# A change to a kernel

A Trainium2 kernel in raw Bass. Each change is traced through the code before it is run; then its result is given, and at the end why.

## The inputs

The reference program's inputs, by name, type and shape:

~~~text
x: float32 [32, 64, 256]
ctx_2048: float32 [32, 64, 256]
mask_1xSxS2_ff0: float32 [1, 64, 64]
L0_attn_Wq: float32 [256, 256]
L0_attn_Wk: float32 [256, 128]
L0_attn_Wv: float32 [256, 128]
L0_attn_Wo: float32 [256, 256]
L0_attn_lam_q1: float32 [8]
L0_attn_lam_k1: float32 [8]
L0_attn_lam_q2: float32 [8]
L0_attn_lam_k2: float32 [8]
L0_attn_g: float32 [16]
L0_xattn_W: float32 [64, 64]
L0_ffn_select_weight: float32 [8, 256, 8]
L0_ffn_select_mean_diff: float32 [8, 256]
L0_ffn_imp_center: float32 [8]
L0_ffn_imp_slope: float32 [8]
L0_ffn_lora_update: float32 [8, 256, 8]
L0_ffn_lora_degen: float32 [8, 256, 8]
L0_ffn_bias_w: float32 [8, 256]
L0_ffn_debias_w: float32 [8, 256]
L1_attn_A_log: float32 [32]
L1_attn_D: float32 [32]
L1_attn_B_w: float32 [64, 256]
L1_attn_B_b: float32 [64]
L1_attn_C_w: float32 [64, 256]
L1_attn_C_b: float32 [64]
L1_attn_dt_w: float32 [32, 256]
L1_attn_dt_b: float32 [32]
L1_attn_out_w: float32 [256, 256]
L1_attn_out_b: float32 [256]
L1_xattn_Wq: float32 [256, 2048]
L1_xattn_bq: float32 [2048]
L1_xattn_Wk: float32 [256, 512]
L1_xattn_bk: float32 [512]
L1_xattn_Wv: float32 [256, 512]
L1_xattn_bv: float32 [512]
L1_xattn_Wo: float32 [2048, 256]
L1_xattn_qn_w: float32 [128]
L1_xattn_kn_w: float32 [128]
L1_ffn_Wg: float32 [8, 256, 256]
L1_ffn_Wu: float32 [8, 256, 256]
L1_ffn_Wd: float32 [8, 256, 256]
L1_ffn_Ga: float32 [2, 256, 64]
L1_ffn_Gb: float32 [2, 64, 256]
L1_ffn_Ua: float32 [2, 256, 64]
L1_ffn_Ub: float32 [2, 64, 256]
L1_ffn_Da: float32 [2, 256, 64]
L1_ffn_Db: float32 [2, 64, 256]
L1_ffn_Wr: float32 [256, 8]
L1_ffn_temperature: float32 [1]
~~~

## The kernel

This version passes the check below. Parts that the changes do not touch are left out, as marked.

~~~python
import math
from contextlib import ExitStack
import numpy as np
import concourse.bass as bass
from concourse import mybir
F32 = mybir.dt.float32
F32R = mybir.dt.float32r
BF16 = mybir.dt.bfloat16
ALU = mybir.AluOpType
ACT = mybir.ActivationFunctionType
AX = mybir.AxisListType
P = 128
BATCH, SEQ, E = 32, 64, 256
TILES = BATCH * SEQ // P
PAIRS = TILES // 2
KC = E // P
# ... lines 17 to 20 left out
class Core:
    def __init__(self, nc, ctx, dram):
        self.nc, self.ctx, self.dram = nc, ctx, dram
        self.psum = ctx.enter_context(nc.psum_tensor("psum", [P, 8, 512], F32))
        self.x = self.sb("x", [P, TILES, E])
        self.row_stats = self.sb("row_stats", [P, TILES, 6])
        self.ident = self.sb("ident", [P, P])
        self.semaphores = []
    def sb(self, name, shape, dtype=F32):
        return self.ctx.enter_context(self.nc.sbuf_tensor(name, shape, dtype))
    def sem(self, name):
        self.semaphores.append(self.nc.alloc_semaphore(name=name))
        return self.semaphores[-1]
# ... lines 34 to 44 left out
        sb = lambda name, shape: scope.enter_context(nc.sbuf_tensor(f"{stage}_{name}", shape, F32))
        self.core = core
# ... lines 47 to 72 left out
    def normalise(self, out, t):
        return self.core.nc.vector.tensor_scalar(
            out, self.core.x[:, t, :], self.mean[:, bass.ts(t, 1)], self.rstd[:, bass.ts(t, 1)],
            ALU.subtract, ALU.mult)
# ... lines 77 to 82 left out
    stats_done = core.sem("first_stats_done")
# ... lines 84 to 107 left out
D_DV = 2 * D_HD
LAMBDA_INIT = 0.8 - 0.6 * math.exp(-0.3 * 12)
RMS_EPS = 1e-6
def differential_attention(core):
    nc, dram, ps, ident = core.nc, core.dram, core.psum, core.ident
    with ExitStack() as scope:
        sb = lambda name, shape, dt=F32: scope.enter_context(nc.sbuf_tensor(f"da_{name}", shape, dt))
        sem = lambda name: core.sem(f"da_{name}")
        ln = RowNorm(core, "da", scope)
# ... lines 117 to 127 left out
        xn, xT = sb("xn", [P, E]), sb("xT", [P, E])
# ... lines 129 to 141 left out
        loaded = sem("loaded")
        consts_set, lam_ready, lam_dots, lam_exps, wo_scaled, lam_steps = (
            sem(n) for n in ("consts_set", "lam_ready", "lam_dots", "lam_exps", "wo_scaled", "lam_steps"))
        xn_ready, xT_psum, xT_ready, projected, v_kept, rot_parts, rot_ready, values_ready, keys_ready = (
            sem(n) for n in ("xn_ready", "xT_psum", "xT_ready", "projected", "v_kept", "rot_parts", "rot_ready", "values_ready", "keys_ready"))
        scored, top_raw, top_ready, shifted, exp_done, probsT_psum, probsT_ready = (
            core.sems("da_" + n, 2) for n in ("scored", "top_raw", "top_ready", "shifted", "exp_done", "probsT_psum", "probsT_ready"))
        heads_psum, headsT_ready, heads_rows, inv_ready, inv_lam, parts_ready, attn_ready, squares_ready, square_sums = (
            sem(n) for n in ("heads_psum", "headsT_ready", "heads_rows", "inv_ready", "inv_lam", "parts_ready", "attn_ready", "squares_ready", "square_sums"))
        rms_logs, rms_ready, scaled_ready, attnT_psum, attnT_ready, out_psum, x_ready, stats_done = (
            sem(n) for n in ("rms_logs", "rms_ready", "scaled_ready", "attnT_psum", "attnT_ready", "out_psum", "x_ready", "stats_done"))
        LOADS = 9 * 16
        block = scope.enter_context(nc.Block())
        def pipeline(eng, turn):
            first, last = 1, TILES - 3
            for t in range(-3, first):
                turn(t, lambda k: 0 <= k < TILES)
            with eng.Fori(first, last) as t:
                turn(t, lambda k: True)
            for t in range(last, TILES + 1):
                turn(t, lambda k: 0 <= k < TILES)
        def started(t, first):
            return not isinstance(t, int) or t >= first
# ... lines 165 to 180 left out
            def turn(t, valid):
                if valid(t):
                    pool.wait_ge(v_kept, t + 1)
                    if started(t, 1):
                        pool.wait_ge(heads_psum, 2 * t)
                    if started(t, -1) and valid(t + 1):
                        pool.wait_ge(keys_ready, t + 2)
                    for half in range(2):
                        rows = slice(64 * half, 64 * half + 64)
                        done = nc.gpsimd.tensor_copy(values[rows, :, :, half * 17:half * 17 + D_DV],
                                                     kept[rows, t].rearrange("p b (h d) -> p b h d", d=D_DV))
                    done.then_inc(values_ready, 1)
                if valid(t + 2):
                    pool.wait_ge(rot_ready, t + 3)
                    if valid(t):
                        pool.wait_ge(values_ready, t + 1)
                    nc.gpsimd.tensor_tensor(
                        keys[:], rot[:, None, 2 * P:3 * P].to_broadcast([P, D_HEADS, P]),
                        head_mask[:, :, None].to_broadcast([P, D_HEADS, P]), ALU.mult).then_inc(keys_ready, 1)
# ... lines 200 to 247 left out
        def _(dve):
# ... lines 249 to 263 left out
            by_head = lambda a: a.rearrange("p (h d) -> p h d", d=D_DV)
            scores = [ps[:, 2 + 2 * r:4 + 2 * r, :].rearrange("p b (h s) -> p (b h) s", s=SEQ) for r in range(2)]
            heads = ps[:, 6:8, :].rearrange("p r (g c) -> p r g c", c=64)
            sums = [heads[:, r, :, 0:34].rearrange("p g (h d) -> p g h d", d=17)[:, :, :, D_DV] for r in range(2)]
# ... lines 268 to 424 left out
PARTS = 3
# ... lines 426 to 428 left out
RING = 3
V_COLS = 32
SELU_SCALE, SELU_ALPHA = 1.0507009873554805, 1.6732632423543772
def feature_attention(core):
    nc, dram, ps, ident = core.nc, core.dram, core.psum, core.ident
    with ExitStack() as scope:
        sb = lambda name, shape, dt=F32: scope.enter_context(nc.sbuf_tensor(f"fa_{name}", shape, dt))
        sem = lambda name: core.sem(f"fa_{name}")
        ln = RowNorm(core, "fa", scope)
        ident_bf = sb("ident_bf", [P, P], BF16)
        w_out = sb("w_out", [P, P])
        rows = sb("rows", [P, E])
# ... lines 441 to 458 left out
        loaded, padded, consts_set, cleared_values, scaled_rstd = (sem(n) for n in ("loaded", "padded", "consts_set", "cleared_values", "scaled_rstd"))
# ... lines 460 to 465 left out
        scored, exp_done, mixed_done, mixedT_ready, mixed_rows, inv_ready, mixed_ready = (
            sem(n) for n in ("scored", "exp_done", "mixed_done", "mixedT_ready", "mixed_rows", "inv_ready", "mixed_ready"))
        mixed_turned, mixed_c_ready, projected, channels_read = (sem(n) for n in ("mixed_turned", "mixed_c_ready", "projected", "channels_read"))
        exp_below_ready, selu_parts, selu_ready, selu_sum, x_ready, stats_done = (
            sem(n) for n in ("exp_below_ready", "selu_parts", "selu_ready", "selu_sum", "x_ready", "stats_done"))
        LOADS, STORES = 2 * PARTS * 16, 2 * PARTS * 16
        block = scope.enter_context(nc.Block())
        def pipeline(eng, turn):
            first, last = 1, TILES - RING
            exists = lambda k: 0 <= k < TILES
            for t in range(-RING, first):
                turn(t, lambda d: (t + d) % RING, lambda d: (t + d) // RING, exists)
            with eng.Fori(0, (last - first) // RING) as i:
                for r in range(RING):
                    turn(RING * i + (first + r), lambda d: (first + r + d) % RING, lambda d: i + (first + r + d) // RING, lambda k: True)
            for t in range(last, TILES + 1):
                turn(t, lambda d: (t + d) % RING, lambda d: (t + d) // RING, exists)
        assert (TILES - RING - 1) % RING == 0
        def started(t, first):
            return not isinstance(t, int) or t >= first
# ... lines 486 to 512 left out
            def turn(t, ring, rounds, valid):
                if valid(t + 3):
                    if started(t, 0):
                        sp.wait_ge(values_psum, t + 1)
                    load_context(t + 3, ring(3))
                if valid(t):
                    max_to_stack(t, ring(0), 1)
                if valid(t + 2):
                    load(t, ring(2), rounds(2))
                if valid(t + 3):
                    store(t, ring(3))
                if valid(t + 1):
                    max_to_stack(t + 1, ring(1), 0)
# ... lines 526 to 548 left out
            def turn(t, ring, rounds, valid):
                if valid(t + 3) and started(t, -2):
                    dve.wait_ge(split_done, t + 3)
                    ln.normalise(rows[:], t + 3).then_inc(rows_ready, 1)
                for b in range(2):
                    for g in range(4):
                        if valid(t + 1):
                            maximum(t + 1, b, 2 * g)
                            maximum(t + 1, b, 2 * g + 1)
                        if g == 1 and b == 0 and valid(t - 1):
                            divide(t - 1, 1)
                        if g == 1 and b == 1 and valid(t):
                            divide(t, 0)
                if valid(t - 1):
                    dve.wait_ge(x_ready, t)
                    nc.vector.bn_stats(core.row_stats[:, t - 1, :], core.x[:, t - 1, :]).then_inc(stats_done, 1)
# ... lines 565 to 668 left out
            def turn(t, ring, rounds, valid):
                if valid(t + 3):
                    split(t + 3, ring(3))
                if valid(t + 1):
                    split_max(t + 1, 0)
                if valid(t - 1):
                    pool.wait_ge(selu_ready, t)
                    nc.gpsimd.tensor_tensor(selu[:], above[:], negative[:], ALU.add).then_inc(selu_sum, 1)
                    pool.wait_ge(selu_sum, t)
                    nc.gpsimd.tensor_tensor(core.x[:, t - 1, :], core.x[:, t - 1, :], selu[:], ALU.add).then_inc(x_ready, 1)
                if valid(t + 1):
                    split_max(t + 1, 1)
# ... lines 681 to 785 left out
F_N, F_S, F_H = 8, 8, 8
# ... lines 787 to 790 left out
WIDE = 4
EXP_LIMIT = 87.0
def selected_update(core):
    nc, dram, ps, ident = core.nc, core.dram, core.psum, core.ident
    with ExitStack() as scope:
        sb = lambda name, shape, dt=F32: scope.enter_context(nc.sbuf_tensor(f"ff_{name}", shape, dt))
        sem = lambda name: core.sem(f"ff_{name}")
        ln = RowNorm(core, "ff", scope)
# ... lines 799 to 801 left out
        center, slope, first = sb("center", [P, F_N]), sb("slope", [P, F_N]), sb("first", [P, F_N])
        ones = sb("ones", [P, P])
        shift_parts, shift = sb("shift_parts", [P, KC, F_IN]), sb("shift", [P, F_IN])
        xn, xT = sb("xn", [P, WIDE, E]), sb("xT", [P, WIDE, E])
# ... lines 806 to 812 left out
        loaded, zeroed, shift_step, shift_psum, shift_ready = (sem(n) for n in ("loaded", "zeroed", "shift_step", "shift_psum", "shift_ready"))
        xn_ready, xT_psum, xT_ready, projected, proj_ready = (sem(n) for n in ("xn_ready", "xT_psum", "xT_ready", "projected", "proj_ready"))
        squares_ready, gate_step, z_ready, gate_exp, hot_ready = (sem(n) for n in ("squares_ready", "gate_step", "z_ready", "gate_exp", "hot_ready"))
        chosen_ready, bias_ready, turned, chosenT_ready, moved_ready, back, x_ready, stats_done = (
            sem(n) for n in ("chosen_ready", "bias_ready", "turned", "chosenT_ready", "moved_ready", "back", "x_ready", "stats_done"))
        LOADS = 6 * 16
# ... lines 819 to 856 left out
        def _(dve):
            ln.on_vector(dve)
            nc.vector.memset(ones[:], 1.0).then_inc(shift_step, 1)
            dve.wait_ge(loaded, LOADS)
            for c in range(KC):
                mean = w_in[:, c, F_MEAN:F_MEAN + F_N]
                nc.vector.tensor_tensor(by_update(shift_parts[:, c, 0:F_SEL], F_S), by_update(w_in[:, c, 0:F_SEL], F_S),
                                        mean[:, :, None].to_broadcast([P, F_N, F_S]), ALU.mult).then_inc(shift_step, 1)
                nc.vector.scalar_tensor_tensor(shift_parts[:, c, F_MEAN:F_MEAN + F_N], mean, 0.5, mean, ALU.mult, ALU.mult).then_inc(shift_step, 1)
                nc.vector.tensor_tensor(by_update(shift_parts[:, c, F_UPD_AT:], F_H), by_update(w_in[:, c, F_UPD_AT:], F_H),
                                        debias[:, c, :, None].to_broadcast([P, F_N, F_H]), ALU.mult).then_inc(shift_step, 1)
            dve.wait_ge(ln.ready, 1)
            dve.wait_ge(shift_ready, 1)
            with dve.Fori(0, TILES // WIDE) as i:
                for u in range(WIDE):
                    ln.normalise(xn[:, u], WIDE * i + u).then_inc(xn_ready, 1)
                for u in range(WIDE):
                    t = WIDE * i + u
                    dve.wait_ge(projected, t + 1)
                    nc.vector.tensor_tensor(proj[:, t, :], ps[:, WIDE + u, 0:F_IN], shift[:], ALU.subtract).then_inc(proj_ready, 1)
            across = lambda a: a[:, :, None].to_broadcast([P, TILES, F_N])
            every = lambda a: a[:, None, :].to_broadcast([P, TILES, F_N])
            nc.vector.tensor_tensor(length[:], ln.rstd[:], ln.rstd[:], ALU.mult).then_inc(gate_step, 1)
            dve.wait_ge(gate_step, 1)
            nc.vector.scalar_tensor_tensor(length[:], length[:], float(E), ln.var[:], ALU.mult, ALU.mult).then_inc(gate_step, 1)
# ... lines 882 to 906 left out
            nc.vector.tensor_tensor(gate[:], gate[:], every(first), ALU.mult).then_inc(gate_step, 1)
            nc.vector.tensor_tensor(keep[:], keep[:], ln.rstd[:], ALU.mult).then_inc(gate_step, 1)
            dve.wait_ge(gate_step, 15)
            nc.vector.tensor_reduce(pick[:], gate[:], AX.X, ALU.max).then_inc(gate_step, 1)
            nc.vector.tensor_tensor(move[:], ln.mean[:], keep[:], ALU.mult).then_inc(gate_step, 1)
# ... lines 912 to 918 left out
            with dve.Fori(0, TILES // WIDE) as i:
                for u in range(WIDE):
                    t = WIDE * i + u
                    nc.vector.tensor_tensor(by_update(chosen[:, u, 0:F_UPD], F_H), by_update(proj[:, t, F_UPD_AT:], F_H),
                                            hot[:, t, :, None].to_broadcast([P, F_N, F_H]), ALU.mult).then_inc(chosen_ready, 1)
# ... lines 924 to 927 left out
                for u in range(WIDE):
# ... lines 929 to 931 left out
                    nc.vector.tensor_tensor(core.x[:, t, :], moved[:, u], ps[:, WIDE + u, 0:E], ALU.add).then_inc(x_ready, 1)
                for u in range(WIDE):
                    t = WIDE * i + u
                    dve.wait_ge(x_ready, t + 1)
                    nc.vector.bn_stats(core.row_stats[:, t, :], core.x[:, t, :]).then_inc(stats_done, 1)
            dve.wait_ge(stats_done, TILES)
        @block.tensor
        def _(pe):
            pe.wait_ge(loaded, LOADS)
# ... lines 941 to 945 left out
            with pe.Fori(0, TILES // WIDE) as i:
                for u in range(WIDE):
                    pe.wait_ge(xn_ready, WIDE * i + u + 1)
                    for c in range(KC):
                        done = nc.tensor.transpose(ps[:, u, c * P:(c + 1) * P], xn[:, u, c * P:(c + 1) * P], ident[:])
                    done.then_inc(xT_psum, 1)
                for u in range(WIDE):
                    pe.wait_ge(xT_ready, WIDE * i + u + 1)
                    for c in range(KC):
                        done = nc.tensor.matmul(ps[:, WIDE + u, 0:F_IN], xT[:, u, c * P:(c + 1) * P], w_in[:, c],
                                                start=(c == 0), stop=(c == KC - 1))
                    done.then_inc(projected, 1)
            with pe.Fori(0, TILES // WIDE) as i:
                for u in range(WIDE):
                    pe.wait_ge(chosen_ready, WIDE * i + u + 1)
                    pe.wait_ge(bias_ready, WIDE * i + u + 1)
                    nc.tensor.transpose(ps[0:F_ROWS, u, 0:P], chosen[:, u], ident[:]).then_inc(turned, 1)
                for u in range(WIDE):
                    pe.wait_ge(chosenT_ready, WIDE * i + u + 1)
                    nc.tensor.matmul(ps[:, WIDE + u, 0:E], chosenT[0:F_ROWS, u], w_back[0:F_ROWS], start=True, stop=True).then_inc(back, 1)
S_HEADS, S_STATE = 32, 64
S_HD = E // S_HEADS
LEVELS = SEQ.bit_length() - 1
def state_space(core):
    nc, dram, ps, ident = core.nc, core.dram, core.psum, core.ident
    with ExitStack() as scope:
        sb = lambda name, shape, dt=F32: scope.enter_context(nc.sbuf_tensor(f"ss_{name}", shape, dt))
        sem = lambda name: core.sem(f"ss_{name}")
        ln = RowNorm(core, "ss", scope)
        w_bc = sb("w_bc", [P, KC, 2 * S_STATE])
        w_dt, w_out = sb("w_dt", [P, KC, S_HEADS]), sb("w_out", [P, KC, E])
        bias_bc = sb("bias_bc", [S_STATE, 2])
# ... lines 978 to 1005 stand in the diff
            for out, src in ((w_bc[:], chunked(dram["ss_w_bc"])), (w_dt[:], chunked(dram["ss_w_dt"])), (w_out[:], chunked(dram["ss_w_out"])),
                             (bias_bc[:], dram["ss_bias_bc"]), (bias_dt[:], dram["ss_bias_dt"]), (skip[:], dram["ss_skip"]),
                             (rate[:], dram["ss_A_log"]), (bias_out[:], dram["ss_bias_out"]), (spans[:], dram["ss_spans"]),
                             (pairs[:], dram["ss_pairs"])):
                sp.dma_start(out, src).then_inc(loaded, 16)
# ... lines 1011 to 1050 stand in the diff
            nc.scalar.activation(dt_tail[:], dt_tail[:], ACT.Ln, bias=1.0).then_inc(tail_log, 1)
# ... lines 1052 to 1072 stand in the diff
            dve.wait_ge(tail_log, 1)
            nc.vector.scalar_tensor_tensor(dt[:], dt[:], 0.0, dt_tail[:], ALU.max, ALU.add).then_inc(soft_step, 1)
            dve.wait_ge(soft_step, 2)
            dve.wait_ge(rate_ready, 1)
            nc.vector.scalar_tensor_tensor(dA[:], dt[:], -1.0, every(rate), ALU.mult, ALU.mult).then_inc(dA_ready, 1)
            dve.wait_ge(scores_ready, TILES)
            nc.vector.tensor_tensor(same[:], scoresT[:], ident[:, None, :].to_broadcast([P, TILES, P]), ALU.mult).then_inc(own_step, 1)
            dve.wait_ge(own_step, 1)
            nc.vector.tensor_reduce(same_dot[:], same[:], AX.X, ALU.add).then_inc(own_step, 1)
            dve.wait_ge(own_step, 2)
# ... lines 1083 to 1160 stand in the diff
G_CHUNK = Q_COLS // G_KV
def three_passes(nc, out, lhsT, rhs, start, stop):
    for k, (i, j) in enumerate(((0, 0), (1, 0), (0, 1))):
        done = nc.tensor.matmul(out, lhsT[i], rhs[j], start=start and k == 0, stop=stop and k == 2)
    return done
def grouped_attention(core):
    nc, dram, ps, ident = core.nc, core.dram, core.psum, core.ident
    with ExitStack() as scope:
        sb = lambda name, shape, dt=F32: scope.enter_context(nc.sbuf_tensor(f"ga_{name}", shape, dt))
        sem = lambda name: core.sem(f"ga_{name}")
        ln = RowNorm(core, "ga", scope)
        raw = sb("raw", [P, KC * Q_COLS])
        w_q_high, w_q_low = sb("w_q_high", [P, KC, Q_COLS], F32R), sb("w_q_low", [P, KC, Q_COLS], F32R)
        w_o_high, w_o_low = sb("w_o_high", [P, G_HEADS, E], F32R), sb("w_o_low", [P, G_HEADS, E], F32R)
        w_k, w_v = sb("w_k", [P, KC, KV_COLS]), sb("w_v", [P, KC, KV_COLS])
        bias_q, bias_v, bias_k = sb("bias_q", [P, Q_COLS]), sb("bias_v", [P, KV_COLS]), sb("bias_k", [P, G_KV])
        gain_q, gain_k, gain = sb("gain_q", [P, 1]), sb("gain_k", [P, 1]), sb("gain", [P, 1])
        mask = sb("mask", [P, SEQ])
        ones, rms_eps = sb("ones", [P, P]), sb("rms_eps", [P, 1])
        xn, ctxT_k, ctxT_v = sb("xn", [P, E]), sb("ctxT_k", [P, KC, P]), sb("ctxT_v", [P, KC, P])
        xT_high, xT_low = sb("xT_high", [P, E], F32R), sb("xT_low", [P, E], F32R)
        q, squares, q_scaled = sb("q", [P, Q_COLS]), sb("squares", [P, Q_COLS]), sb("q_scaled", [P, Q_COLS])
# ... lines 1183 to 1186 left out
        scoresT = sb("scoresT", [P, G_HEADS * SEQ])
# ... lines 1188 to 1191 left out
        loaded, w_q_loaded, w_o_loaded, consts_set, zeroed = (sem(n) for n in ("loaded", "w_q_loaded", "w_o_loaded", "consts_set", "zeroed"))
        w_q_highs, w_q_split, w_o_highs, w_o_split = (sem(n) for n in ("w_q_highs", "w_q_split", "w_o_highs", "w_o_split"))
        ctx_k_ready, ctx_v_ready, xn_ready, xT_psum, xT_highs, xT_ready = (
            sem(n) for n in ("ctx_k_ready", "ctx_v_ready", "xn_ready", "xT_psum", "xT_highs", "xT_ready"))
# ... lines 1196 to 1199 left out
        scored, scoresT_ready, turned, masked, top_ready, shifted, exp_done, totals, inv_ready, probs_ready = (
            sem(n) for n in ("scored", "scoresT_ready", "turned", "masked", "top_ready", "shifted", "exp_done", "totals", "inv_ready", "probs_ready"))
        probsT_psum, probsT_ready, mixed_psum, mixed_highs, mixed_lows, out_psum, x_ready, stats_done = (
            sem(n) for n in ("probsT_psum", "probsT_ready", "mixed_psum", "mixed_highs", "mixed_lows", "out_psum", "x_ready", "stats_done"))
        LOADS = 9 * 16
        HALF = G_HEADS // 2
        block = scope.enter_context(nc.Block())
        def pipeline(eng, turn):
            first, last = 1, TILES - 2
            for t in range(-2, first):
                turn(t, lambda k: 0 <= k < TILES)
            with eng.Fori(first, last) as t:
                turn(t, lambda k: True)
            for t in range(last, TILES + 1):
                turn(t, lambda k: 0 <= k < TILES)
        def started(t, first):
            return not isinstance(t, int) or t >= first
        @block.sync
        def _(sp):
            ctx_rows = chunked(dram["ctxT"])
            for g in range(G_KV):
                columns = slice(g * G_CHUNK, (g + 1) * G_CHUNK)
                sp.dma_start(raw[:].rearrange("p (c q) -> p c q", c=KC)[:, :, columns], chunked(dram["ga_w_q"])[:, :, columns]).then_inc(w_q_loaded, 16)
            for out, src in ((bias_q[:], dram["ga_bias_q"].to_broadcast([P, Q_COLS])),
                             (w_k[:], chunked(dram["ga_w_k"])), (w_v[:], chunked(dram["ga_w_v"])),
                             (bias_v[:], dram["ga_bias_v"].to_broadcast([P, KV_COLS])), (bias_k[:], dram["ga_bias_k"]),
                             (gain_q[:], dram["ga_gain_q"]), (gain_k[:], dram["ga_gain_k"]),
                             (mask[0:SEQ], dram["mask"]), (mask[SEQ:P], dram["mask"])):
                sp.dma_start(out, src).then_inc(loaded, 16)
            def turn(t, valid):
                if valid(t + 1):
                    if started(t, 0):
                        sp.wait_ge(k_psum, t + 1)
                    sp.dma_start(ctxT_k[:], ctx_rows[:, :, bass.ts(t + 1, P)]).then_inc(ctx_k_ready, 16)
                if valid(t):
                    if started(t, 1):
                        sp.wait_ge(v_psum, t)
                    sp.dma_start(ctxT_v[:], ctx_rows[:, :, bass.ts(t, P)]).then_inc(ctx_v_ready, 16)
                if isinstance(t, int) and t == -1:
                    sp.wait_ge(w_q_split, KC)
                    sp.dma_start(raw[:].rearrange("p (h e) -> p h e", e=E), chunked(dram["ga_w_o"])).then_inc(w_o_loaded, 16)
            pipeline(sp, turn)
            sp.wait_ge(ctx_v_ready, 16 * TILES)
            sp.wait_ge(loaded, LOADS)
        @block.gpsimd
        def _(pool):
            nc.gpsimd.memset(values[:], 0.0).then_inc(zeroed, 1)
            pool.wait_ge(zeroed, 1)
            def turn(t, valid):
                if valid(t + 1):
                    pool.wait_ge(k_ready, t + 2)
                    nc.gpsimd.tensor_tensor(k_squares[:], k_raw[:], k_raw[:], ALU.mult).then_inc(k_squared, 1)
                if valid(t + 1):
                    for half in range(2):
                        heads = slice(HALF * half, HALF * (half + 1))
                        columns = slice(HALF * G_HD * half, HALF * G_HD * (half + 1))
                        pool.wait_ge(q_invs, 2 * t + (half + 3))
                        nc.gpsimd.tensor_tensor(q_scaled[:, columns].rearrange("p (h d) -> p h d", d=G_HD), q[:, columns].rearrange("p (h d) -> p h d", d=G_HD),
                                                q_inv[:, heads, None].to_broadcast([P, HALF, G_HD]), ALU.mult).then_inc(q_scaled_ready, 1)
                if isinstance(t, int) and t == -1:
                    pool.wait_ge(w_o_highs, 1)
                    nc.gpsimd.tensor_tensor(w_o_low[:], raw[:].rearrange("p (h e) -> p h e", e=E), w_o_high[:].bitcast(F32), ALU.subtract).then_inc(w_o_split, 1)
            pipeline(pool, turn)
        @block.scalar
        def _(act):
            act.preload_act_table_set(EXP_LN)
            ln.on_scalar(act)
            act.wait_ge(loaded, LOADS)
# ... lines 1268 to 1271 left out
            def query_rms(n, half):
                heads = slice(HALF * half, HALF * (half + 1))
                act.wait_ge(q_sums, 2 * n + (half + 1))
                nc.scalar.activation(q_log[:, heads], q_sum[:, heads], ACT.Ln, bias=rms_eps[:], scale=1.0 / G_HD).then_inc(q_logs, 1)
# ... lines 1276 to 1329 left out
        def _(dve):
# ... lines 1331 to 1347 left out
            def biased(n, g):
# ... lines 1349 to 1351 left out
            def query_sums(n, half):
                columns = slice(HALF * G_HD * half, HALF * G_HD * (half + 1))
# ... lines 1354 to 1418 left out
        def _(pe):
# ... lines 1420 to 1422 left out
            def query(n, g):
                if g >= 2:
                    pe.wait_ge(q_ready, 4 * n + (g - 1))
                for c in range(KC):
                    rows, columns = slice(c * P, (c + 1) * P), slice(g * G_CHUNK, (g + 1) * G_CHUNK)
# ... lines 1428 to 1535 left out
M_EXPERTS, M_FF = 8, 256
M_RANK, M_LORA = 64, 2
FT = M_FF // P
ZONE_CENTER, ZONE_LOW, ZONE_HIGH = 1.0 / math.e, 0.5 - math.log(4.0 / 3.0), 0.5
ZONE_WIDTH, FALLBACK_WIDTH, TINY = 0.1, 0.3, 1e-8
QUAD = 4
def mixture(core):
    nc, dram, ps, ident = core.nc, core.dram, core.psum, core.ident
    with ExitStack() as scope:
        sb = lambda name, shape, dt=F32: scope.enter_context(nc.sbuf_tensor(f"mo_{name}", shape, dt))
        sem = lambda name: core.sem(f"mo_{name}")
        ln = RowNorm(core, "mo", scope)
# ... lines 1548 to 1552 left out
        temperature, first = sb("temperature", [P, 1]), sb("first", [P, M_EXPERTS])
        xn, xT = sb("xn", [P, QUAD, E]), sb("xT", [P, QUAD, E])
# ... lines 1555 to 1563 left out
        loaded, folded_psum, folded, xn_ready, xT_psum, xT_ready, xT_highs, xT_lows, routed, logits_ready, route_step, inverted = (
            sem(n) for n in ("loaded", "folded_psum", "folded", "xn_ready", "xT_psum", "xT_ready", "xT_highs", "xT_lows", "routed",
                             "logits_ready", "route_step", "inverted"))
# ... lines 1567 to 1571 left out
        LOADS = 5 * 16
# ... lines 1573 to 1581 left out
        def _(sp):
# ... lines 1583 to 1593 left out
            rows = dram["out"].rearrange("(t p) e -> p t e", p=P)
# ... lines 1595 to 1641 left out
            def turn(i, later):
                for e in range(M_EXPERTS):
                    for f in range(FT):
                        j = FT * e + f
                        act.wait_ge(wide_psum, MIDS * i + (j + 1))
                        nc.scalar.activation(silu[:, j % 4], ps[:, j % 4, 0:2 * P], ACT.Silu).then_inc(silu_ready, 1)
                        if later(j - 1):
                            middle_high(i, j - 1)
                    if isinstance(i, int) and e + RAW < M_EXPERTS:
                        split_high(e + RAW)
# ... lines 1652 to 1654 left out
        def _(dve):
# ... lines 1656 to 1753 left out
            def middle_low(i, j):
                place = (slice(None), j // FT % 4, j % FT)
# ... lines 1756 to 1766 left out
            def turn(i, later):
                for e in range(M_EXPERTS):
                    if later(e - LAG - 1):
                        add(i, e - LAG - 1, later)
                    for f in range(FT):
                        j = FT * e + f
                        middle(i, j)
                        if later(j - 1):
                            middle_low(i, j - 1)
# ... lines 1776 to 1780 left out
        def _(pe):
# ... lines 1782 to 1807 left out
            def widen(i, e, later):
                if isinstance(i, int):
                    pe.wait_ge(w_lows, MATRICES * e + UP + 1)
                for f in range(FT):
# ... lines 1812 to 1814 left out
                    for k in (GATE, UP):
                        for c in range(KC):
                            columns, rows = slice(f * P, (f + 1) * P), bass.ts(i, 2 * P)
# ... lines 1818 to 1833 left out
            def turn(i, later):
                for e in range(M_EXPERTS):
                    widen(i, e, later)
                    if later(e - LAG):
                        narrow(i, e - LAG, later)
                if isinstance(i, int):
                    pe.wait_ge(w_lows, MATRICES * M_EXPERTS)
# ... lines 1841 to 1844 left out
def decoder(nc, dram, stages=None):
    with ExitStack() as ctx:
        for name in ("q_parts", "k_parts"):
            dram[name] = nc.dram_tensor(name, (STACK, BATCH * C_HEADS, E), BF16, kind="Internal").ap()
        core = Core(nc, ctx, dram)
# ... lines 1850 to 1855 left out
        if stages is not None and 6 not in stages:
# ... lines 1857 to 1864 left out
def swapped(w):
    rows = w.shape[0]
    return w.reshape(rows, -1, 2, D_HD // 2)[:, :, ::-1].reshape(rows, -1)
def layout(inputs):
# ... lines 1869 to 1873 left out
    rows = np.arange(P)
# ... lines 1875 to 1889 left out
    w_out = np.zeros((2, SEQ, 2, SEQ), f32)
# ... lines 1891 to 1908 left out
    spans, pairs = [], []
# ... lines 1910 to 1930 left out
def kernel(**inputs):
# ... lines 1932 to 1935 left out
    dram = {n: nc.dram_tensor(f"in_{n}", v.shape, mybir.dt.from_np(v.dtype), kind="ExternalInput").ap() for n, v in arrays.items()}
    dram["out"] = nc.dram_tensor("out", (BATCH * SEQ, E), F32, kind="ExternalOutput").ap()
# ... lines 1938 to 1940 left out
~~~

## The check

Each version is built for the chip and then run in the instruction-level simulator with its race detector on. The run must end, and the outputs must be finite and agree with the reference within bounds. A version can fail by a data race, a semaphore race, a deadlock, NaN or inf, wrong values, a read of memory that it has not written, or a refusal by the build. The simulator fills memory that was never written with NaN and refuses most reads of bytes that still belong to an earlier tile.

## Change 1, to the kernel above

~~~diff
--- before.py
+++ after.py
@@ -978,28 +978,41 @@
         bias_dt, skip, rate, bias_out = sb("bias_dt", [P, S_HEADS]), sb("skip", [P, S_HEADS]), sb("rate", [P, S_HEADS]), sb("bias_out", [P, E])
         spans = sb("spans", [P, LEVELS, P])
         pairs = sb("pairs", [P, LEVELS, P])
-        xn, xT = sb("xn", [P, 2, E]), sb("xT", [P, 2, E])
-        bcT = sb("bcT", [S_STATE, 2, 2, P])
+        xn, xn_kept = sb("xn", [P, 2, E]), sb("xn_kept", [P, TILES, E])
+        xT, bcT = sb("xT", [P, 2, E]), sb("bcT", [S_STATE, 2, 2, P])
         dt, dt_tail, dA = (sb(name, [P, TILES, S_HEADS]) for name in ("dt", "dt_tail", "dA"))
         scoresT = sb("scoresT", [P, TILES, P])
         same, same_dot = sb("same", [P, TILES, P]), sb("same_dot", [P, TILES])
         own = sb("own", [P, TILES, S_HEADS])
-        decay = sb("decay", [P, TILES, LEVELS, S_HEADS])
-        level_scores = sb("level_scores", [P, 2, LEVELS, P])
-        xdt, inputs = sb("xdt", [P, 2, E]), sb("inputs", [P, 2, LEVELS, E])
-        own_rows, outputs = sb("own_rows", [P, 2, E]), sb("outputs", [P, 2, LEVELS, E])
+        decay, decay_dt = (sb(name, [P, TILES, LEVELS, S_HEADS]) for name in ("decay", "decay_dt"))
+        level_scores, inputs = sb("level_scores", [P, 2, LEVELS, P]), sb("inputs", [P, 2, LEVELS, E])
+        outputs, own_rows = sb("outputs", [P, LEVELS, E]), sb("own_rows", [P, 2, E])
+        sums = sb("sums", [P, 2, LEVELS // 2, E])
         yT = sb("yT", [P, 2, E])
         loaded = sem("loaded")
-        xn_ready, xT_psum, xT_ready, projected, bc_ready, dt_raw, scored, scores_ready = (
-            sem(n) for n in ("xn_ready", "xT_psum", "xT_ready", "projected", "bc_ready", "dt_raw", "scored", "scores_ready"))
-        soft_step, tail_exp, tail_log, rate_ready, dA_ready, spans_psum, decay_ready, own_step = (
-            sem(n) for n in ("soft_step", "tail_exp", "tail_log", "rate_ready", "dA_ready", "spans_psum", "decay_ready", "own_step"))
-        pool_step, inputs_ready, own_ready, biased, level_ready, level_psum, outputs_ready, y_psum, yT_ready, out_psum, x_ready, stats_done = (
-            sem(n) for n in ("pool_step", "inputs_ready", "own_ready", "biased", "level_ready", "level_psum", "outputs_ready",
+        xn_ready, xn_kept_ready, xT_psum, xT_ready, projected, bc_ready, dt_raw, scored, scores_ready = (
+            sem(n) for n in ("xn_ready", "xn_kept_ready", "xT_psum", "xT_ready", "projected", "bc_ready", "dt_raw", "scored", "scores_ready"))
+        soft_step, tail_exp, tail_log, rate_ready, dA_ready, spans_psum, decay_ready, decay_dt_ready, own_step = (
+            sem(n) for n in ("soft_step", "tail_exp", "tail_log", "rate_ready", "dA_ready", "spans_psum", "decay_ready", "decay_dt_ready", "own_step"))
+        inputs_ready, own_ready, biased, level_ready, level_psum, outputs_ready, sums_ready, y_psum, yT_ready, out_psum, x_ready, stats_done = (
+            sem(n) for n in ("inputs_ready", "own_ready", "biased", "level_ready", "level_psum", "outputs_ready", "sums_ready",
                              "y_psum", "yT_ready", "out_psum", "x_ready", "stats_done"))
         LOADS = 10 * 16
         by_head = lambda a: a.rearrange("p (h d) -> p h d", d=S_HD)
         per_head = lambda a: a[:, :, None].to_broadcast([P, S_HEADS, S_HD])
+        def pipeline(eng, turn, before):
+            first = 3
+            rounds = (TILES - before - first) // 2
+            exists = lambda k: 0 <= k < TILES
+            for t in range(-before, first):
+                turn(t, lambda d: (t + d) % 2, exists)
+            with eng.Fori(0, rounds) as i:
+                for r in range(2):
+                    turn(2 * i + (first + r), lambda d: (first + r + d) % 2, lambda k: True)
+            for t in range(first + 2 * rounds, TILES + 1):
+                turn(t, lambda d: (t + d) % 2, exists)
+        def started(t, first):
+            return not isinstance(t, int) or t >= first
         block = scope.enter_context(nc.Block())
         @block.sync
         def _(sp):
@@ -1011,40 +1024,45 @@
             sp.wait_ge(loaded, LOADS)
         @block.gpsimd
         def _(pool):
+            pool.wait_ge(loaded, LOADS)
+            with pool.Fori(0, TILES) as t:
+                pool.wait_ge(xn_kept_ready, t + 1)
+                nc.gpsimd.tensor_tensor(core.x[:, t, :], core.x[:, t, :], bias_out[:], ALU.add).then_inc(biased, 1)
             pool.wait_ge(own_step, 4)
-            pool.wait_ge(decay_ready, LEVELS)
-            with pool.Fori(0, PAIRS) as i:
-                for u in range(2):
-                    t = 2 * i + u
-                    pool.wait_ge(xn_ready, t + (TILES + 1))
-                    nc.gpsimd.tensor_tensor(by_head(xdt[:, u]), by_head(xn[:, u]), per_head(dt[:, t, :]), ALU.mult).then_inc(pool_step, 1)
-                    pool.wait_ge(pool_step, t + 1)
-                    nc.gpsimd.tensor_tensor(inputs[:, u].rearrange("p m (h d) -> p m h d", d=S_HD),
-                                            by_head(xdt[:, u])[:, None].to_broadcast([P, LEVELS, S_HEADS, S_HD]),
-                                            decay[:, t, :, :, None].to_broadcast([P, LEVELS, S_HEADS, S_HD]), ALU.mult).then_inc(inputs_ready, 1)
-                for u in range(2):
-                    t = 2 * i + u
-                    nc.gpsimd.tensor_tensor(by_head(own_rows[:, u]), by_head(xn[:, u]), per_head(own[:, t, :]), ALU.mult).then_inc(own_ready, 1)
-                    nc.gpsimd.tensor_tensor(core.x[:, t, :], core.x[:, t, :], bias_out[:], ALU.add).then_inc(biased, 1)
+            pool.wait_ge(decay_dt_ready, LEVELS)
+            def turn(t, place, valid):
+                if valid(t + 2):
+                    if started(t, 0):
+                        pool.wait_ge(level_psum, t + 1)
+                    nc.gpsimd.tensor_tensor(inputs[:, place(2)].rearrange("p m (h d) -> p m h d", d=S_HD),
+                                            by_head(xn_kept[:, t + 2, :])[:, None].to_broadcast([P, LEVELS, S_HEADS, S_HD]),
+                                            decay_dt[:, t + 2, :, :, None].to_broadcast([P, LEVELS, S_HEADS, S_HD]), ALU.mult).then_inc(inputs_ready, 1)
+                if valid(t + 1):
+                    if started(t, 1):
+                        pool.wait_ge(y_psum, t)
+                    nc.gpsimd.tensor_tensor(by_head(own_rows[:, place(1)]), by_head(xn_kept[:, t + 1, :]), per_head(own[:, t + 1, :]),
+                                            ALU.mult).then_inc(own_ready, 1)
+            pipeline(pool, turn, 2)
         @block.scalar
         def _(act):
             act.preload_act_table_set(EXP_LN)
             ln.on_scalar(act)
             act.wait_ge(loaded, LOADS)
             nc.scalar.activation(rate[:], rate[:], ACT.Exp).then_inc(rate_ready, 1)
-            with act.Fori(0, PAIRS) as i:
-                ns = [act.snap(2 * i + (u + 1)) for u in range(2)]
-                for u, n in enumerate(ns):
-                    act.wait_ge(xT_psum, n)
-                    nc.scalar.copy(xT[:, u], ps[:, u, 0:E]).then_inc(xT_ready, 1)
-                for u, n in enumerate(ns):
-                    act.wait_ge(projected, n)
+            def project(t, place, valid):
+                if valid(t + 1):
+                    act.wait_ge(xT_psum, t + 2)
+                    nc.scalar.copy(xT[:, place(1)], ps[:, place(1), 0:E]).then_inc(xT_ready, 1)
+                if valid(t):
+                    act.wait_ge(projected, t + 1)
                     for k in range(2):
-                        done = nc.scalar.activation(bcT[:, u, k], ps[0:S_STATE, 2 + u, k * P:(k + 1) * P], ACT.Identity, bias=bias_bc[:, k:k + 1])
+                        done = nc.scalar.activation(bcT[:, place(0), k], ps[0:S_STATE, 2 + place(0), k * P:(k + 1) * P],
+                                                    ACT.Identity, bias=bias_bc[:, k:k + 1])
                     done.then_inc(bc_ready, 1)
-                for u, n in enumerate(ns):
-                    act.wait_ge(scored, n)
-                    nc.scalar.copy(scoresT[:, 2 * i + u, :], ps[:, 6 + u, 0:P]).then_inc(scores_ready, 1)
+                if valid(t - 1):
+                    act.wait_ge(scored, t)
+                    nc.scalar.copy(scoresT[:, t - 1, :], ps[:, 6 + place(-1), 0:P]).then_inc(scores_ready, 1)
+            pipeline(act, project, 1)
             act.wait_ge(soft_step, 1)
             nc.scalar.activation(dt_tail[:], dt_tail[:], ACT.Exp, scale=-1.0).then_inc(tail_exp, 1)
             act.wait_ge(tail_exp, 1)
@@ -1052,21 +1070,27 @@
             for m in range(LEVELS):
                 act.wait_ge(spans_psum, m + 1)
                 nc.scalar.activation(decay[:, :, m, :], ps[:, m, :].rearrange("p (t h) -> p t h", h=S_HEADS), ACT.Exp).then_inc(decay_ready, 1)
-            with act.Fori(0, PAIRS) as i:
-                for u in range(2):
-                    act.wait_ge(y_psum, 2 * i + (u + 1))
-                    nc.scalar.copy(yT[:, u], ps[:, 6 + u, 0:E]).then_inc(yT_ready, 1)
+            def turn(t, place, valid):
+                if valid(t):
+                    act.wait_ge(y_psum, t + 1)
+                    nc.scalar.copy(yT[:, place(0)], ps[:, 6, place(0) * E:(place(0) + 1) * E]).then_inc(yT_ready, 1)
+            pipeline(act, turn, 2)
         @block.vector
         def _(dve):
             ln.on_vector(dve)
             dve.wait_ge(ln.ready, 1)
-            dve.wait_ge(loaded, LOADS)
-            with dve.Fori(0, PAIRS) as i:
-                for u in range(2):
-                    ln.normalise(xn[:, u], 2 * i + u).then_inc(xn_ready, 1)
-                for u in range(2):
-                    dve.wait_ge(projected, 2 * i + (u + 1))
-                    nc.vector.tensor_tensor(dt[:, 2 * i + u, :], ps[:, 4 + u, 0:S_HEADS], bias_dt[:], ALU.add).then_inc(dt_raw, 1)
+            def project(t, place, valid):
+                if valid(t + 2):
+                    if started(t, 0):
+                        dve.wait_ge(xT_psum, t + 1)
+                    ln.normalise(xn[:, place(2)], t + 2).then_inc(xn_ready, 1)
+                    ln.normalise(xn_kept[:, t + 2, :], t + 2).then_inc(xn_kept_ready, 1)
+                if isinstance(t, int) and t == 0:
+                    dve.wait_ge(loaded, LOADS)
+                if valid(t):
+                    dve.wait_ge(projected, t + 1)
+                    nc.vector.tensor_tensor(dt[:, t, :], ps[:, 4 + place(0), 0:S_HEADS], bias_dt[:], ALU.add).then_inc(dt_raw, 1)
+            pipeline(dve, project, 2)
             every = lambda a: a[:, None, :].to_broadcast([P, TILES, S_HEADS])
             dve.wait_ge(dt_raw, TILES)
             nc.vector.scalar_tensor_tensor(dt_tail[:], dt[:], -1.0, dt[:], ALU.mult, ALU.max).then_inc(soft_step, 1)
@@ -1083,78 +1107,91 @@
             nc.vector.tensor_tensor(own[:], dt[:], same_dot[:, :, None].to_broadcast([P, TILES, S_HEADS]), ALU.mult).then_inc(own_step, 1)
             dve.wait_ge(own_step, 3)
             nc.vector.tensor_tensor(own[:], own[:], every(skip), ALU.add).then_inc(own_step, 1)
-            dve.wait_ge(decay_ready, LEVELS)
-            with dve.Fori(0, PAIRS) as i:
-                for u in range(2):
-                    ln.normalise(xn[:, u], 2 * i + u).then_inc(xn_ready, 1)
-                for u in range(2):
-                    nc.vector.tensor_tensor(level_scores[:, u], pairs[:], scoresT[:, 2 * i + u, None, :].to_broadcast([P, LEVELS, P]),
+            for m in range(LEVELS):
+                dve.wait_ge(decay_ready, m + 1)
+                nc.vector.tensor_tensor(decay_dt[:, :, m, :], decay[:, :, m, :], dt[:], ALU.mult).then_inc(decay_dt_ready, 1)
+            def turn(t, place, valid):
+                if valid(t):
+                    if started(t, 1):
+                        dve.wait_ge(sums_ready, t)
+                    dve.wait_ge(level_psum, t + 1)
+                    nc.vector.tensor_tensor(outputs[:].rearrange("p m (h d) -> p m h d", d=S_HD),
+                                            ps[:, 3 * place(0):3 * place(0) + 3, :].rearrange("p k (m h d) -> p (k m) h d", m=2, d=S_HD),
+                                            decay[:, t, :, :, None].to_broadcast([P, LEVELS, S_HEADS, S_HD]), ALU.mult).then_inc(outputs_ready, 1)
+                    dve.wait_ge(outputs_ready, t + 1)
+                    nc.vector.tensor_tensor(sums[:, place(0)], outputs[:, 0:LEVELS // 2], outputs[:, LEVELS // 2:], ALU.add).then_inc(sums_ready, 1)
+                if valid(t + 2):
+                    nc.vector.tensor_tensor(level_scores[:, place(2)], pairs[:], scoresT[:, t + 2, None, :].to_broadcast([P, LEVELS, P]),
                                             ALU.mult).then_inc(level_ready, 1)
-                for u in range(2):
-                    t = 2 * i + u
-                    dve.wait_ge(level_psum, t + 1)
-                    nc.vector.tensor_tensor(outputs[:, u].rearrange("p m (h d) -> p m h d", d=S_HD),
-                                            ps[:, 3 * u:3 * u + 3, :].rearrange("p k (m h d) -> p (k m) h d", m=2, d=S_HD),
-                                            decay[:, t, :, :, None].to_broadcast([P, LEVELS, S_HEADS, S_HD]), ALU.mult).then_inc(outputs_ready, 1)
-                for u in range(2):
-                    t = 2 * i + u
-                    dve.wait_ge(out_psum, t + 1)
-                    dve.wait_ge(biased, t + 1)
-                    nc.vector.tensor_tensor(core.x[:, t, :], core.x[:, t, :], ps[:, 6 + u, E:2 * E], ALU.add).then_inc(x_ready, 1)
-                    dve.wait_ge(x_ready, t + 1)
-                    nc.vector.bn_stats(core.row_stats[:, t, :], core.x[:, t, :]).then_inc(stats_done, 1)
+                if valid(t - 1):
+                    dve.wait_ge(out_psum, t)
+                    dve.wait_ge(biased, TILES)
+                    nc.vector.tensor_tensor(core.x[:, t - 1, :], core.x[:, t - 1, :], ps[:, 7, place(-1) * E:(place(-1) + 1) * E],
+                                            ALU.add).then_inc(x_ready, 1)
+                    dve.wait_ge(x_ready, t)
+                    nc.vector.bn_stats(core.row_stats[:, t - 1, :], core.x[:, t - 1, :]).then_inc(stats_done, 1)
+            pipeline(dve, turn, 2)
             dve.wait_ge(stats_done, TILES)
         @block.tensor
         def _(pe):
-            pe.wait_ge(loaded, LOADS)
-            with pe.Fori(0, PAIRS) as i:
-                ns = [pe.snap(2 * i + (u + 1)) for u in range(2)]
-                for u, n in enumerate(ns):
-                    pe.wait_ge(xn_ready, n)
+            def project(t, place, valid):
+                if valid(t + 1):
+                    pe.wait_ge(xn_ready, t + 2)
                     for c in range(KC):
-                        done = nc.tensor.transpose(ps[:, u, c * P:(c + 1) * P], xn[:, u, c * P:(c + 1) * P], ident[:])
+                        done = nc.tensor.transpose(ps[:, place(1), c * P:(c + 1) * P], xn[:, place(1), c * P:(c + 1) * P], ident[:])
                     done.then_inc(xT_psum, 1)
-                for u, n in enumerate(ns):
-                    pe.wait_ge(xT_ready, n)
-                    rows = lambda c: xT[:, u, c * P:(c + 1) * P]
+                if isinstance(t, int) and t == -1:
+                    pe.wait_ge(loaded, LOADS)
+                if valid(t):
+                    pe.wait_ge(xT_ready, t + 1)
+                    if started(t, 2):
+                        pe.wait_ge(dt_raw, t - 1)
+                    rows = lambda c: xT[:, place(0), c * P:(c + 1) * P]
                     for k in range(2):
                         for c in range(KC):
-                            nc.tensor.matmul(ps[0:S_STATE, 2 + u, k * P:(k + 1) * P], w_bc[:, c, k * S_STATE:(k + 1) * S_STATE], rows(c),
+                            nc.tensor.matmul(ps[0:S_STATE, 2 + place(0), k * P:(k + 1) * P], w_bc[:, c, k * S_STATE:(k + 1) * S_STATE], rows(c),
                                              start=(c == 0), stop=(c == KC - 1))
                     for c in range(KC):
-                        done = nc.tensor.matmul(ps[:, 4 + u, 0:S_HEADS], rows(c), w_dt[:, c], start=(c == 0), stop=(c == KC - 1))
+                        done = nc.tensor.matmul(ps[:, 4 + place(0), 0:S_HEADS], rows(c), w_dt[:, c], start=(c == 0), stop=(c == KC - 1))
                     done.then_inc(projected, 1)
-                for u, n in enumerate(ns):
-                    pe.wait_ge(bc_ready, n)
-                    nc.tensor.matmul(ps[:, 6 + u, 0:P], bcT[:, u, 0], bcT[:, u, 1], start=True, stop=True).then_inc(scored, 1)
+                if valid(t - 1):
+                    pe.wait_ge(bc_ready, t)
+                    if started(t, 3):
+                        pe.wait_ge(scores_ready, t - 2)
+                    nc.tensor.matmul(ps[:, 6 + place(-1), 0:P], bcT[:, place(-1), 0], bcT[:, place(-1), 1], start=True, stop=True).then_inc(scored, 1)
+            pipeline(pe, project, 1)
             pe.wait_ge(dA_ready, 1)
-            pe.wait_ge(bc_ready, TILES)
             for m in range(LEVELS):
                 nc.tensor.matmul(ps[:, m, :], spans[:, m], dA[:].rearrange("p t h -> p (t h)"), start=True, stop=True).then_inc(spans_psum, 1)
-            with pe.Fori(0, PAIRS) as i:
-                ns = [pe.snap(2 * i + (u + 1)) for u in range(2)]
-                for u, n in enumerate(ns):
-                    pe.wait_ge(level_ready, n)
-                    pe.wait_ge(inputs_ready, n)
+            def turn(t, place, valid):
+                if valid(t + 1):
+                    pe.wait_ge(level_ready, t + 2)
+                    pe.wait_ge(inputs_ready, t + 2)
+                    if started(t, 1):
+                        pe.wait_ge(outputs_ready, t)
                     for m in range(LEVELS):
-                        done = nc.tensor.matmul(ps[:, 3 * u + m // 2, (m % 2) * E:(m % 2 + 1) * E], level_scores[:, u, m], inputs[:, u, m],
-                                                start=True, stop=True)
+                        done = nc.tensor.matmul(ps[:, 3 * place(1) + m // 2, (m % 2) * E:(m % 2 + 1) * E], level_scores[:, place(1), m],
+                                                inputs[:, place(1), m], start=True, stop=True)
                     done.then_inc(level_psum, 1)
-                for u, n in enumerate(ns):
-                    pe.wait_ge(own_ready, n)
-                    pe.wait_ge(outputs_ready, n)
+                if valid(t - 1):
+                    pe.wait_ge(yT_ready, t)
+                    if started(t, 3):
+                        pe.wait_ge(x_ready, t - 2)
                     for c in range(KC):
-                        y = ps[:, 6 + u, c * P:(c + 1) * P]
-                        nc.tensor.matmul(y, own_rows[:, u, c * P:(c + 1) * P], ident[:], start=True, stop=False)
-                        for m in range(LEVELS):
-                            done = nc.tensor.matmul(y, outputs[:, u, m, c * P:(c + 1) * P], ident[:], start=False, stop=(m == LEVELS - 1))
-                    done.then_inc(y_psum, 1)
-                for u, n in enumerate(ns):
-                    pe.wait_ge(yT_ready, n)
-                    for c in range(KC):
-                        done = nc.tensor.matmul(ps[:, 6 + u, E:2 * E], yT[:, u, c * P:(c + 1) * P], w_out[:, c],
+                        done = nc.tensor.matmul(ps[:, 7, place(-1) * E:(place(-1) + 1) * E], yT[:, place(-1), c * P:(c + 1) * P], w_out[:, c],
                                                 start=(c == 0), stop=(c == KC - 1))
                     done.then_inc(out_psum, 1)
+                if valid(t):
+                    pe.wait_ge(own_ready, t + 1)
+                    pe.wait_ge(sums_ready, t + 1)
+                    for c in range(KC):
+                        columns = slice(c * P, (c + 1) * P)
+                        y = ps[:, 6, place(0) * E + c * P:place(0) * E + (c + 1) * P]
+                        nc.tensor.matmul(y, own_rows[:, place(0), columns], ident[:], start=True, stop=False)
+                        for m in range(LEVELS // 2):
+                            done = nc.tensor.matmul(y, sums[:, place(0), m, columns], ident[:], start=False, stop=(m == LEVELS // 2 - 1))
+                    done.then_inc(y_psum, 1)
+            pipeline(pe, turn, 2)
 G_HEADS, G_KV, G_HD = 16, 4, 128
 G_GROUP = G_HEADS // G_KV
 Q_COLS, KV_COLS = G_HEADS * G_HD, G_KV * G_HD
~~~

### Trace

**1. The hunks, in order.**
- Hunk 1: adds `xn_kept` [P,16,256], `decay_dt` [P,16,6,32] and `sums` [P,2,3,256]. `outputs` becomes the single buffer [P,6,256], and `xdt` is dropped. New semaphores are `xn_kept_ready`, `decay_dt_ready` and `sums_ready`; `pool_step` goes. Adds `pipeline` and `started`.
- Hunk 2: Pool runs a bias loop over `core.x` first, then pipelined `inputs` and `own_rows`. ACT's projection phase is pipelined over banks 0/1, 2/3 and 6/7.
- Hunk 3: ACT copies `yT` from the halves of bank 6. DVE's projection is pipelined and writes `xn_kept`.
- Hunk 4: DVE computes `decay_dt`, `outputs` and `sums`, and reads the halves of bank 7. PE is pipelined, `pe.wait_ge(bc_ready, TILES)` is removed, y goes to bank 6 and the out-projection to bank 7.

**2. Constants and loop cover.** TILES = 16 and LEVELS = 6. With `before=2`, rounds = 11//2 = 5: prologue t = -2..2, loop t = 3..12, epilogue 13..16. The largest loop index is t+2 = 14. With `before=1`, rounds = 6: loop 3..14, epilogue 15..16, largest index t+1 = 15. Every tile is covered once, in range. The lambdas are called inside their own iteration, so `r` and `t` hold the right values.

**3. Space.** Per partition: +16 KiB (`xn_kept`), +12 KiB (`decay_dt`), +6 KiB (`sums`), -6 KiB (`outputs`), -2 KiB (`xdt`). The printed buffers of this stage plus `core.x` come to about 115 KiB, far from the limit. `RowNorm`'s buffers and the total semaphore count are left out; the net gain is two semaphores.

**4. Pool bias loop against the normalise reads.** Pool writes `core.x[:, t]` after `xn_kept_ready >= t+1`. DVE reads tile t first for `xn`, then for `xn_kept`, and the second read carries the increment. VectorE's queue is strict FIFO and the earlier access is only a read of x. What `ln.on_vector` reads is left out; it precedes `ln.ready`. DVE's later add waits for `biased >= TILES`. Pool reads `xn_kept` after its loop has waited up to 16, which covers all tiles.

**5. Projection phase.**
- `xn[place(2)]` for tile t+2 overwrites tile t, guarded by `xT_psum >= t+1`.
- The PE transpose of tile t+1 goes into bank (t+1)%2, read by ACT for tile t-1. PE waited `xT_ready >= t` in turn t-1, so that copy is complete.
- ACT's `xT` write for tile t+1 overwrites tile t-1, read by PE's projection in turn t-1. ACT waits `xT_psum >= t+2`, issued in PE's turn t, after those matmuls. The Trainium skill, "PSUM — Partial Sum Buffer", states that matmuls start and complete in program order, so this holds.
- Banks 2/3 for tile t follow ACT's read of tile t-2; PE waited `bc_ready >= t-1` in turn t-1.
- Banks 4/5 are guarded by `dt_raw >= t-1`.
- `bcT` for tile t overwrites tile t-2, read by the score matmul in PE's turn t-1; `projected >= t+1` comes from turn t, later in order.
- Score bank for tile t-1 follows tile t-3: `scores_ready >= t-2`.

Each reuse in this phase has its line.

**6. The removed `bc_ready >= TILES` wait.** PE's turn t = 16 waits `bc_ready >= 16` before the last score matmul. `dA_ready` follows `dt_raw >= TILES` on DVE. Banks 0-5 are therefore free for the `spans` matmuls. The first level matmuls need `inputs_ready`, which follows `decay_dt_ready >= 6`, hence `decay_ready >= 6`, so ACT has finished with banks 0-5. Banks 6/7 are first rewritten after DVE's `scores_ready >= TILES`, through `sums_ready` and then `yT_ready`.

**7. Level buffers in the main phase.**
- `inputs` for tile t+2 waits `level_psum >= t+1`. `level_scores` for t+2 follows the same wait in DVE's turn t; tiles 0 and 1 are first uses.
- Level matmuls for tile t+1 reuse the banks of t-1: `outputs_ready >= t`.
- `outputs` rewrite waits `sums_ready >= t`.
- `own_rows` for tile t+1 waits `y_psum >= t`.
- `sums[place(0)]` for tile t overwrites tile t-2, read by PE's y in turn t-2. DVE waited `level_psum >= t+1`, issued in PE's turn t-1, later in matmul order.
- `yT` for tile t overwrites t-2, read by the out matmul in PE's turn t-1; `y_psum >= t+1` comes in turn t.

No gap appears in SBUF.

**8. Bank 6: does y(t) overlap ACT's read of y(t-1)?** Both halves lie in bank 6. In turn t, PE waits `yT_ready >= t` before the out matmul, and y(t) comes after it. ACT's read of tile t-1 is complete by then. ACT's read of tile t ends before y(t+1), by `yT_ready >= t+1` in the next turn. The groups for c = 0 and c = 1 run one after the other, so the second `start=True` clears bits of a finished group only. Bank 6 is serialised.

**9. Bank 7: does out(t-1) overlap DVE's read of out(t-2)?** PE writes `ps[:, 7, place(-1) * E:...]` in turn t, guarded by `pe.wait_ge(x_ready, t - 2)`. That count means tiles 0..t-3 have been read, which protects the same half only. Tile t-2 sits in the other half of the same bank, and its read gives `x_ready = t-1`.

By hand, at t = 2: PE writes tile 1 to columns 256:512, and `started(2, 3)` is false, so there is no `x_ready` wait. DVE reads tile 0 from columns 0:256 at the end of its turn 1. Before this write, PE's waits on DVE were `sums_ready >= 2` (turn 1), `level_ready >= 4` and `outputs_ready >= 2` (turn 2). `level_ready = 4` is tile 3, written in DVE's turn 1 just before `dve.wait_ge(out_psum, 1)` and the bank 7 read. None of these comes after that read. `inputs_ready >= 4` comes from Pool's turn 1, which waited `level_psum >= 2` and earlier `y_psum`, all PE counts. `yT_ready >= 2` leads back to y(1) and `sums_ready >= 2`, again before the read.

At t = 8: the write of tile 7 waits `x_ready >= 6`, while the read of tile 6 raises it to 7. At t = 16: the write of tile 15 waits for 14, while the read of tile 14 raises it to 15. On every turn from 2 on a PE write and a DVE read of bank 7, all 128 partitions, are unordered. The Trainium skill, "PSUM — Partial Sum Buffer", states that two engines on one bank and quadrant collide even at disjoint columns, so the guard must be by bank.

Timing: PE runs six level matmuls between `level_ready` and this write, while DVE does one add, so the two may often miss in time. Nothing orders them, however.

**10. Deadlock.** DVE turn t needs `level_psum >= t+1` (PE turn t-1) and `out_psum >= t` (PE turn t). PE turn t needs `level_ready >= t+2` and `outputs_ready >= t` from DVE turn t-1, and `sums_ready >= t+1` from the start of DVE turn t, after the out matmul. Pool's turn t needs `level_psum >= t+1` and `y_psum >= t`, both from PE turn t-1. No cycle forms.

**11. Values.** `inputs` = xn · (decay · dt), as before. `sums` pairs levels m and m+3, and the three sums plus `own_rows` give the same total up to rounding. `core.x` gets the bias once, after both normalisations. The new operands are SBUF-only on Pool, with one PSUM input on DVE.

**12. Weighing.** SBUF reuse, counts and values close. The one open item is bank 7, where PE's write of tile t-1 and DVE's read of tile t-2 share a bank with no order, first at PE's turn 2. Byte-level tracking would see disjoint columns, which leaves room for a pass. The forecast is a PSUM bank conflict reported as a data race.

Verdict before the run: it fails with a data race (chance of passing: 24 in 100).

### Result

The version failed with a data race.

~~~text
PsumBankConflict: PSUM bank conflict (core 0): PE WRITE(psum) and the earlier DVE READ(psum) both use PSUM bank 7, partitions 0-31, and nothing orders them: the earlier instruction is DVE instruction #919 and engine PE is only synchronized with DVE instructions through #918.
Prior Instruction I-5166 : DVE TensorTensor wait:S[ss_biased]>=16 out=[dt.float32@x_set:[[4096, 128], [1, 256]]] in=[dt.float32@x_set:[[4096, 128], [1, 256]], dt.float32@psum_set+3584:[[4096, 128], [1, 256]]] op=AluOpType.add  update:S[ss_x_ready]++1
Current Instruction I-5475 :  PE Matmult wait:S[ss_yT_ready]>=2 out=[dt.float32@psum_set+3840:[[4096, 128], [1, 256]]] in=[dt.float32@ss_w_out_set:[[512, 128], [1, 256]], dt.float32@ss_yT_set+256:[[512, 128], [1, 128]]] start_tensor_calc=True stop_tensor_calc=False tile_size=(128, 128) tile_position=(0, 0) 
~~~

## Trying a fix

Step 9 found this fault. DVE #919 reads tile 0 at `psum_set+3584`; PE writes tile 1 at +3840, bank 7's other half, ordered only through #918. The write needs `x_ready >= t - 1`, starting at turn 2, to cover the adjacent tile's read.

~~~diff
--- before.py
+++ after.py
@@ -1176,6 +1176,6 @@
                 if valid(t - 1):
                     pe.wait_ge(yT_ready, t)
-                    if started(t, 3):
-                        pe.wait_ge(x_ready, t - 2)
+                    if started(t, 2):
+                        pe.wait_ge(x_ready, t - 1)
                     for c in range(KC):
                         done = nc.tensor.matmul(ps[:, 7, place(-1) * E:(place(-1) + 1) * E], yT[:, place(-1), c * P:(c + 1) * P], w_out[:, c],
~~~

Count `t - 1` means that DVE has read tiles 0 to t-2, so no bank 7 read is open when tile t-1 is written. DVE reaches that count in its turn t-1, which needs only `out_psum >= t - 1` and `level_psum >= t` from earlier PE turns, so no cycle forms. No buffer or semaphore is added. Bank 6 and the level banks already have covering waits; the remaining risk is a later fault hidden by the first. Chance of passing: 90 in 100.

The patched version passed the check.

The pass confirms that `x_ready >= t - 1` from turn 2 closes the race and that no deadlock follows; the patched version was not run on a chip. It cures the fault and gives up only an overlap within bank 7 that was never safe. The forecast's "needs only" leaves out DVE's `biased >= TILES`: Pool supplies it in a loop that waits for projection-phase counts, so it closes no cycle.

## Why change 1 failed

The rule, from the Trainium skill, "PSUM — Partial Sum Buffer", is that two engines on one bank and quadrant collide even at disjoint columns, so the write has to be ordered, directly or through other waits, after the other engine's earlier reads anywhere in that bank and quadrant. Before the change, `ps[:, 6 + u, E:2 * E]` gave the two tiles of a pair a bank each. A chip would be harmed whenever the two accesses overlap in time: the skill page reports error 1004 and wrong read data (not run).

The trace in hindsight. Two details were false, and neither touched the verdict. Step 3's figure of about 115 KiB is the stage's printed buffers alone; with the 16 KiB of `core.x` the total is about 131 KiB, still well within the limit. Step 9 says that Pool waited on an earlier `y_psum` before `inputs_ready` reached 4, but `started(t, 1)` skips that wait in turn 0, and in turn 1 it comes after the `inputs` write.

Step 9 decided the case and named the reported pair and turn. The result settles the doubt in step 12: the check follows bank and quadrant, not bytes. It also settles step 9's timing remark, since the missing order alone is reported. Steps 3 and 4 rested on left-out `RowNorm` lines and said so. No second fault was named, and the patched version showed none.

To carry over. When a pipelined change double-buffers a matmul output in two column halves of one PSUM bank, on the same quadrants, check that TensorE's write is ordered after the other engine's read of the previous tile, not only after its read of the tile two back, including in prologue turns where `started` skips the wait.
